# A change to a kernel

A Trainium2 kernel in raw Bass. Each change is traced through the code before it is run; then its result is given, and at the end why.

## The inputs

From the reference program:

~~~python
kernel_name = 'mk_lm_tower_d1_tok_ids768_r4_295233'
~~~

The reference program's inputs, by name, type and shape:

~~~text
x: int32 [32, 256]
mask_BS_i1_0: int32 [32, 256]
L0_tok_emb_word: float32 [8000, 192]
L0_tok_emb_pos: float32 [1024, 192]
L0_tok_emb_ln_s: float32 [192]
L0_tok_emb_ln_b: float32 [192]
L0_tok_Wq: float32 [4, 192, 192]
L0_tok_bq: float32 [4, 192]
L0_tok_Wk: float32 [4, 192, 192]
L0_tok_bk: float32 [4, 192]
L0_tok_Wv: float32 [4, 192, 192]
L0_tok_bv: float32 [4, 192]
L0_tok_Wo: float32 [4, 192, 192]
L0_tok_bo: float32 [4, 192]
L0_tok_ln1_s: float32 [4, 192]
L0_tok_ln1_b: float32 [4, 192]
L0_tok_W1: float32 [4, 192, 768]
L0_tok_b1: float32 [4, 768]
L0_tok_W2: float32 [4, 768, 192]
L0_tok_b2: float32 [4, 192]
L0_tok_ln2_s: float32 [4, 192]
L0_tok_ln2_b: float32 [4, 192]
L0_attn_W_attn: float32 [192, 576]
L0_attn_b_attn: float32 [576]
L0_attn_W_proj: float32 [192, 192]
L0_attn_b_proj: float32 [192]
L0_ffn_gate_weight: float32 [16, 192]
L0_ffn_Wg: float32 [16, 768, 192]
L0_ffn_Wu: float32 [16, 768, 192]
L0_ffn_Wd: float32 [16, 192, 768]
L0_ffn_Ws_g: float32 [384, 192]
L0_ffn_Ws_u: float32 [384, 192]
L0_ffn_Ws_d: float32 [192, 384]
~~~

## The kernel

This version passes the check below. Parts that the changes do not touch are left out, as marked.

~~~python
import numpy as np
import concourse.bass as bass
from concourse import mybir
from collections import namedtuple
from contextlib import ExitStack
F32 = mybir.dt.float32
BF16 = mybir.dt.bfloat16
I32 = mybir.dt.int32
ALU = mybir.AluOpType
ACT = mybir.ActivationFunctionType
AX = mybir.AxisListType.X
P = 128
D = 192
# ... lines 14 to 16 left out
S = 256
W = 64
T = S // P
FF = 768
FC = FF // P
FS = 384
FSC = FS // P
E = 16
NST = 2
# ... lines 26 to 29 left out
XROW = SIG0 + E
NEG_BAND = -1.0e30
NEG_KEY = -1.0e30
M_FLOOR = -4.0e9
SCALE = 0.25
ST = (0, 1)
BAND_COLS = [(0, 0, 192), (192, 64, 192)]
CAUSAL_Q = [(0, 0, 128), (128, 0, 256)]
CAUSAL_K = [(0, 0, 256), (256, 128, 128)]
SCOLS = 384
# ... lines 40 to 42 left out
TOK_BACK_LINKS = 6
MASK_LINKS = 1
# ... lines 45 to 50 stand in the diff
Turn = namedtuple("Turn", "s it pair wqk wv wb wf")
PROD = (6, 10, 13)
LEAD = 2
def constants():
    def cols(ranges, fn):
        m = np.zeros((P, SCOLS), np.float32)
        for t, (c, f0, w) in enumerate(ranges):
# ... lines 58 to 68 left out
    far = cols(BAND_COLS, lambda a, b: np.where((np.abs(a // W - b // W) <= 1) & (np.abs(a - b) > W), -NEG_BAND, 0.0))
# ... lines 70 to 84 left out
    before = same & (r[:, None] < r[None, :])
# ... lines 86 to 96 left out
def wait_apart(eng, sem, value, held, held_value):
    eng.lower_val(value)
    eng.wait_ge(held, held_value)
    eng.wait_ge(sem, value)
class Semaphores:
    def __init__(self, nc):
        self.nc, self.all = nc, []
    def __call__(self, name):
        self.all.append(self.nc.alloc_semaphore(name))
        return self.all[-1]
    def lift(self, sems):
        for s in sems:
            self.nc.sync.sem_inc(s, 1)
        self.nc.all_engine_barrier()
    def close(self):
        self.nc.clear_and_free_semaphores(self.all)
        self.nc.all_engine_barrier()
        self.all = []
class Phase:
    def __init__(self, sems, counts, tag, lifted):
        self.n, self.lifted = counts, lifted
        self.sem = {k: [sems(f"{tag}_{k}{s}") for s in ST] for k in counts}
        sems.lift([x for k in lifted for x in self.sem[k]])
    def value(self, key, it, k=None):
        n = self.n[key]
        return it * n + ((n if k is None else k) + (key in self.lifted))
    def wait(self, eng, key, s, it, k=None):
        assert k != 0 or key in self.lifted, key
        eng.wait_ge(self.sem[key][s], self.value(key, it, k))
    def wait_apart(self, eng, key, s, it, k, held, held_value):
        wait_apart(eng, self.sem[key][s], self.value(key, it, k), held, held_value)
    def inc(self, ins, key, s):
        ins.then_inc(self.sem[key][s], 16 if key in ("h_in", "am_in", "h_st", "x_st", "y_st", "s_st", "xp", "mr", "mT", "r_in") else 1)
def build(nc, a, out, B, L, V):
    ctx = ExitStack()
    with ctx:
        N = B * S
        NT = N // P
        PAIRS = B // NST
        NIT = L * PAIRS
        CAP = N // E * 2
        hbuf = nc.dram_tensor("hbuf", [(L + 1) * N + NST * S, D], F32, kind="Internal").ap()
        xs = nc.dram_tensor("xs", [N, XROW], F32, kind="Internal").ap()
# ... lines 140 to 274 stand in the diff
    NIT = L * PAIRS
    with ExitStack() as ctx:
        sb = lambda name, shape, dt: ctx.enter_context(nc.sbuf_tensor(name, shape, dt))
        sbs = lambda name, shape, dt: [sb(f"{name}{s}", shape, dt) for s in ST]
        sem = Semaphores(nc)
        banks = [ctx.enter_context(nc.psum_tensor(f"banks{s}", [P, 4, 512], F32)) for s in ST]
# ... lines 281 to 291 left out
        eye = sb("eye", [P, P], F32)
        eyeb = sb("eyeb", [P, P], BF16)
        maskf = sb("maskf", [P, 4, SCOLS], F32)
        maskb = sb("maskb", [P, 4, SCOLS], BF16)
        far = sb("far", [P, SCOLS + T], F32)
        rope = sb("rope", [P, T, 3, DH], F32)
        kb_i = sb("kb_i", [P, NT], I32)
        kb = sb("kb", [P, NT + T], F32)
        amc = sb("amc", [P, NT], F32)
        live = sb("live", [P, NT + T], F32)
        amp = sb("amp", [P, NT], F32)
        half = sb("half", [P, T], F32)
        hcur = sbs("hcur", [P, T, D], F32)
# ... lines 305 to 328 left out
        hout = sbs("hout", [P, T, D], F32)
        stt = sbs("stt", [P, T, 6], F32)
        mv = sbs("mv", [P, T, 2], F32)
        ve = sbs("ve", [P, T], F32)
# ... lines 333 to 338 stand in the diff
        sig = sbs("sig", [P, T, E], F32)
# ... lines 340 to 345 stand in the diff
            aT_ps=1, aT=1, wo_ps=1, var1=1, rstd1=1, h1=1, h1T_ps=1, h1T=1)
        ctx.callback(sem.close)
        layer_sems = Semaphores(nc)
        tok = Phase(layer_sems, dict(
# ... lines 350 to 355 stand in the diff
            for c in range(2):
                for t in range(T):
                    last = nc.tensor.transpose(dst[0:DC, c * S + t * P:c * S + (t + 1) * P],
                                               src[:, t, c * DC:(c + 1) * DC], eye[:])
            return last
        def pe_hidden_T(ph, pe, G, F, causal):
# ... lines 362 to 364 left out
            ph.wait(pe, "x0" if causal else "h_in", s, G.it)
# ... lines 366 to 429 left out
        def pe_products(ph, pe, K, g, kcols):
# ... lines 431 to 437 left out
            at = (g % 2) * S
# ... lines 439 to 478 left out
        def up_cols(ph, f):
            at = f * P if ph is tok else (f % 2) * FS + (f // 2) * P
# ... lines 481 to 701 left out
        class Chain:
            def __init__(self, ph, dve, turn, key):
                self.ph, self.dve, self.key, self.s, self.k = ph, dve, key, turn.s, 0
                self.base = turn.it * ph.n[key]
            def link(self, fn):
                if self.k:
                    self.wait()
                self.inc(fn())
            def inc(self, ins):
                self.k += 1
                ins.then_inc(self.ph.sem[self.key][self.s], 1)
            def wait(self):
                self.dve.wait_ge(self.ph.sem[self.key][self.s], self.base + self.k)
            def wait_apart(self, held, held_value):
                wait_apart(self.dve, self.ph.sem[self.key][self.s], self.base + self.k, held, held_value)
            def end(self):
                assert self.k == self.ph.n[self.key], (self.key, self.k)
# ... lines 719 to 798 left out
        def dve_row_max(ph, dve, F, p, qcols):
            s = F.s
            ph.wait(dve, "sc1", s, F.it, 2 * p + 2)
            src, at = banks[s][:, 2 * (p % 2):2 * (p % 2) + 2, :], slice(2 * p, 2 * p + 2)
# ... lines 803 to 838 left out
        def input_norm_begin(ph, dve, turn):
            ch = Chain(ph, dve, turn, "nl")
            ph.wait(dve, "h_in", turn.s, turn.it)
            norm_stats(ch, hcur[turn.s])
            norm_mean(ch)
            norm_var(ch, "var0", 1e-5)
# ... lines 845 to 851 stand in the diff
                dve_sums(ph, dve, bc, K, amp[:, bass.ds(K.pair * (NST * T) + s * T, T)])
                dve_divide(ph, dve, bc, K, True)
            if F:
# ... lines 855 to 860 stand in the diff
                bc.inc(nc.vector.tensor_tensor(flat_tok(h1[s]), bank[s][1][:, 0:2 * D], flat_tok(resid[s]), ALU.add))
                bc.wait()
# ... lines 863 to 868 left out
                bc.end()
            if G:
                ph.wait(dve, "qk", G.s, G.it)
                second = Chain(ph, dve, G, "sl")
# ... lines 873 to 878 stand in the diff
                ph.wait(dve, "w2_ps", b, B.it)
                ph.wait(dve, "hb2", b, B.it)
                ph.wait(dve, "h_st", b, B.it, 0)
                ph.inc(nc.vector.tensor_tensor(flat_tok(hout[b]), bank[1 - b][0][:, 0:2 * D], flat_tok(resid2[b]), ALU.add),
# ... lines 883 to 967 left out
        def pool_rstd(ph, pool, turn, var, done):
            s = turn.s
            ph.wait(pool, var, s, turn.it)
            ph.inc(nc.gpsimd.tensor_tensor(rstd[s][:], ve[s][:], half[:], ALU.pow), done, s)
        def pool_masks(ph, pool, F):
            s = F.s
            mc = Chain(ph, pool, F, "ml")
            ph.wait(pool, "am_in", s, F.it)
            ph.wait(pool, "h1", s, F.it, 0)
            mc.inc(nc.gpsimd.tensor_tensor(amb[s][:], far[:, 0:SCOLS], amb[s][:], ALU.mult))
# ... lines 978 to 986 stand in the diff
                pool.wait_ge(w_back, K.wb)
# ... lines 988 to 993 stand in the diff
            if F:
                input_rstd(ph, pool, F.s, F.it + 1)
            if K:
                pool_rstd(ph, pool, K, "var1", "rstd1")
        def sp_maxima(ph, sp, F, held, held_value):
# ... lines 999 to 1002 left out
            ph.wait_apart(sp, "mr", s, F.it, None, held, held_value)
            sp.wait_ge(held, held_value)
# ... lines 1005 to 1025 stand in the diff
                    turn(0, it, n, l))
            half_of(tok, eng, new(1, it + 2, 0), new(0, it + 2, 0), turn(1, it + 1, n + 1, l), turn(0, it + 1, n + 1, l),
                    turn(1, it, n, l))
            half_of(tok, eng, new(0, it + 3, 1), new(1, it + 2, 0), new(0, it + 2, 0), turn(1, it + 1, n + 1, l),
# ... lines 1030 to 1032 left out
        def causal_layer(eng, half_of, ph):
# ... lines 1034 to 1038 left out
            with eng.Fori(0, PAIRS - 2) as i:
                half_of(ph, eng, seq(0, i + 2), seq(1, i + 1), seq(0, i + 1), seq(1, i), seq(0, i))
                half_of(ph, eng, seq(1, i + 2), seq(0, i + 2), seq(1, i + 1), seq(0, i + 1), seq(1, i))
            n = PAIRS - 1
            half_of(ph, eng, None, seq(1, n), seq(0, n), seq(1, n - 1), seq(0, n - 1))
# ... lines 1044 to 1066 stand in the diff
                nc.vector.memset(stack[s][:, :, 1, :, DC + 1:DC + 3], -1.0).then_inc(c_ok, 1)
            nc.vector.memset(ve[0][:], 1.0).then_inc(c_ok, 1)
            nc.vector.memset(ve[1][:], 1.0).then_inc(c_ok, 1)
            for s in ST:
                nc.vector.memset(hTa[s][DC:DC + 1], 1.0)
# ... lines 1072 to 1097 stand in the diff
                    tok.wait_apart(sp, "h1", s, F.it, 0, c_in, 112)
                    rows = hbuf[bass.ds(F.it * (NST * S) + s * S, S), :]
                    tok.inc(sp.dma_start(resid[s][:], rows.rearrange("(t p) d -> p t d", p=P)), "r_in", s)
                def transposes(V, K):
# ... lines 1102 to 1104 left out
                    tok.wait_apart(sp, "stk", s, V.it, None, c_in, 112)
                    if K:
                        tok.wait(sp, "sc2", K.s, K.it)
                    sp.wait_ge(c_in, 112)
# ... lines 1109 to 1111 left out
                def load_masks(F):
                    tok.wait_apart(sp, "ms", F.s, F.it, None, c_in, 112)
                    load_am(F.pair + 1, F.s)
                def store(B):
                    s = B.s
                    tok.wait_apart(sp, "h2", s, B.it, None, c_in, 112)
                    rows = hbuf[bass.ds((B.it + PAIRS) * (NST * S) + s * S, S), :]
                    tok.inc(sp.dma_start(rows.rearrange("(t p) d -> p t d", p=P), hout[s][:]), "h_st", s)
                def load_qk(l):
                    sp.dma_start(wqk[:], a["wqkv"][bass.ds(l, 1), :, :, 0:2 * D].rearrange("o p c n -> (o p) c n")).then_inc(w_qk, 16)
                def load_v(l):
                    sp.dma_start(wv[:], a["wqkv"][bass.ds(l, 1), :, :, 2 * D:3 * D].rearrange("o p c n -> (o p) c n")).then_inc(w_v, 16)
                def load_back(l):
                    sp.dma_start(wo[:], a["wo"][bass.ds(l, 1)].rearrange("o p c n -> (o p) c n")).then_inc(w_back, 16)
                    sp.dma_start(vec[:], a["vec"][bass.ds(l, 1), 4 * D:7 * D].to_broadcast([P, 3 * D])).then_inc(w_back, 16)
                def load_ffn(l):
                    for dst, key in ((w1, "w1"), (w2, "w2")):
# ... lines 1129 to 1155 stand in the diff
                        tok.wait_apart(sp, "qk", 1, it + 1, None, c_in, 112)
                        load_qk(l + 1)
                    def next_v():
                        tok.wait_apart(sp, "v", 1, it + 1, None, c_in, 112)
                        load_v(l + 1)
# ... lines 1161 to 1168 stand in the diff
                    half(new(1, it + 2, 0), new(0, it + 2, 0), turn(1, it + 1, -1, l), turn(0, it + 1, n + 1, l),
                         turn(1, it, n, l))
                    half(new(0, it + 3, 1), new(1, it + 2, 0), new(0, it + 2, 0), turn(1, it + 1, n + 1, l),
                         turn(0, it + 1, n + 1, l), next_back)
                    half(new(1, it + 3, 1), new(0, it + 3, 1), new(1, it + 2, 0), new(0, it + 2, 0),
# ... lines 1174 to 1190 stand in the diff
                sp.wait_ge(w_v, 16 * (L + 1))
# ... lines 1192 to 1197 stand in the diff
                    sp.wait_ge(tok.sem["am_in"][s], 16 * (NIT + 1))
                    sp.wait_ge(tok.sem["xp"][s], 32 * NIT + 1)
                    sp.wait_ge(tok.sem["mr"][s], 16 * NIT)
                    sp.wait_ge(tok.sem["mT"][s], 16 * NIT)
# ... lines 1202 to 1217 stand in the diff
                token_layers(pe, tensor_token)
        layer_sems.close()
        car = Phase(sem, dict(
# ... lines 1221 to 1225 left out
        with nc.Block() as block:
            @block.sync
            def _(sp):
                sp.dma_start(gw[:], a["gw"]).then_inc(c_in, 16)
                def load_h(i, s):
                    rows = hbuf[bass.ds(i * (NST * S) + (L * N + s * S), S), :]
                    car.inc(sp.dma_start(hcur[s][:], rows.rearrange("(t p) d -> p t d", p=P)), "h_in", s)
                def sync_half(ph, sp, G, V, F, K, B):
                    if F:
# ... lines 1235 to 1237 left out
                        ph.wait_apart(sp, "h1", s, F.it, 0, c_in, 16 * 8)
                        rows = hbuf[bass.ds(F.it * (NST * S) + (L * N + s * S), S), :]
                        ph.inc(sp.dma_start(resid[s][:], rows.rearrange("(t p) d -> p t d", p=P)), "r_in", s)
                    if V:
# ... lines 1242 to 1244 left out
                        ph.wait_apart(sp, "stk", s, V.it, None, c_in, 16 * 8)
                        if K:
                            ph.wait(sp, "sc2", K.s, K.it)
                        sp.wait_ge(c_in, 16 * 8)
# ... lines 1249 to 1253 left out
                    if B:
                        s = B.s
                        rows = bass.ds(B.it * (NST * S) + s * S, S)
                        ph.wait(sp, "sig", s, B.it)
                        ph.inc(sp.dma_start(xs[rows, :].rearrange("(t p) d -> p t d", p=P), xr[s][:]), "x_st", s)
                        ph.wait_apart(sp, "sT", s, B.it, None, c_in, 16 * 8)
# ... lines 1260 to 1265 left out
                for s in ST:
                    for key, n in (("h_in", PAIRS + 1), ("x_st", PAIRS), ("s_st", PAIRS), ("y_st", PAIRS), ("xp", 2 * PAIRS),
                                   ("mr", PAIRS), ("mT", PAIRS), ("r_in", PAIRS)):
                        sp.wait_ge(car.sem[key][s], 16 * n + (key in car.lifted))
            @block.gpsimd
            def _(pool):
                for s in ST:
                    input_rstd(car, pool, s, 0)
                causal_layer(pool, pool_causal, car)
            @block.scalar
            def _(act):
                act.wait_ge(c_in, 16 * 8)
                causal_layer(act, scalar_causal, car)
            @block.vector
            def _(dve):
                dve.wait_ge(c_in, 16 * 8)
                for s in ST:
                    input_norm_begin(car, dve, Turn(s, 0, 0, None, None, None, None))
                    input_norm_end(car, dve, Turn(s, 0, 0, None, None, None, None))
                causal_layer(dve, vector_causal, car)
            @block.tensor
            def _(pe):
                pe.wait_ge(c_in, 16 * 8)
                causal_layer(pe, tensor_causal, car)
def route(nc, a, xs, sd, ids_d, out, N, CAP):
# ... lines 1291 to 1294 left out
    G = CAP // P
# ... lines 1296 to 1299 left out
    with ExitStack() as ctx:
        sem = Semaphores(nc)
# ... lines 1302 to 1304 left out
        before = sel("before", [P, P], F32)
# ... lines 1306 to 1331 left out
        sb = lambda name, shape, dt: ctx.enter_context(nc.sbuf_tensor("exp_" + name, shape, dt))
        eye = sb("eye_x", [P, P], F32)
# ... lines 1334 to 1360 left out
        chain, blk_in, blk_out, hl_ok, tr_ok, hlT_ok = (sem("s_chain"), sem("s_bin"), sem("s_bout"),
# ... lines 1362 to 1366 left out
        block = ctx.enter_context(nc.Block())
        @block.sync
        def _(sp):
# ... lines 1370 to 1399 left out
        def _(pool):
            def gather(i, u):
                wait_apart(pool, i_in[u], i * 16 + 16, eye_in, 16)
                for g in range(G):
                    pool.indirect_dma_start(xg[u][:, g, :], None, xs,
                                            bass.IndirectOffsetOnAxis(ap=idx[u][:, g:g + 1], axis=0)
                                            ).then_inc(g_in[u], 16)
            def scatter(i, u):
                if not (isinstance(i, int) and i * 2 + u == 0):
                    pool.wait_ge(y_st, (i * 2 + u) * (16 * G))
                for g in range(G):
                    if g % 2 == 0:
                        wait_apart(pool, y_ok, (i * 2 + u) * NX + (g // 2 + 2), eye_in, 16)
                    pool.indirect_dma_start(y_out, bass.IndirectOffsetOnAxis(ap=idx[u][:, g:g + 1], axis=0),
                                            yb[u][:, g, :], None, compute_op=ALU.add).then_inc(y_st, 16)
            pool.wait_ge(eye_in, 16)
            gather(0, 0)
            gather(0, 1)
            for u in U:
                scatter(0, u)
                gather(1, u)
            with pool.Fori(1, E // 2 - 1) as i:
                for u in U:
                    scatter(i, u)
                    gather(i + 1, u)
            for u in U:
                scatter(E // 2 - 1, u)
        @block.scalar
        def _(act):
            def read_xT(e):
                for k in range(1, NX, 2):
                    act.wait_ge(xT_ps, e * NX + k + 1)
                    nc.scalar.copy(xT[:, :, k * 2 * P:(k + 1) * 2 * P], ps_x[k % 2][:].rearrange("p (c n) -> p c n", c=2)
                                   ).then_inc(xT_s, 1)
            def gates(e):
                for k in range(NF):
                    act.wait_ge(g_ps, e * NF + k + 1)
                    act.wait_ge(hid_ok, e * NF + max(k, 1))
                    nc.scalar.activation(sg[k % 2][:], ps_g[k % 2][:], ACT.Silu).then_inc(sg_ok, 1)
            read_xT(0)
            with act.Fori(0, E // 2 - 1) as i:
                for u in U:
                    gates(i * 2 + u)
                    read_xT(i * 2 + (u + 1))
            gates(E - 2)
            read_xT(E - 1)
            gates(E - 1)
        @block.vector
        def _(dve):
# ... lines 1449 to 1468 left out
            def link(ins):
                n[0] += 1
                ins.then_inc(chain, 1)
                dve.wait_ge(chain, n[0])
# ... lines 1473 to 1583 left out
        def _(pe):
# ... lines 1585 to 1622 left out
            def gate_up(i, u):
# ... lines 1624 to 1627 left out
                def piece(n, c, top, start, stop):
# ... lines 1629 to 1635 left out
                    rows = slice(0, D64) if top else slice(D64, P)
# ... lines 1637 to 1654 left out
            def ids(j, u):
# ... lines 1656 to 1701 left out
def kernel(**inputs):
# ... lines 1703 to 1705 left out
    tok = {k[len("L0_tok_"):]: v for k, v in g.items() if k.startswith("L0_tok_")}
    B = g["x"].shape[0]
    L = tok["Wq"].shape[0]
    V = tok["emb_word"].shape[0]
# ... lines 1710 to 1744 left out
~~~

## The check

Each version is built for the chip and then run in the instruction-level simulator with its race detector on. The run must end, and the outputs must be finite and agree with the reference within bounds. A version can fail by a data race, a semaphore race, a deadlock, NaN or inf, wrong values, a read of memory that it has not written, or a refusal by the build. The simulator fills memory that was never written with NaN and refuses most reads of bytes that still belong to an earlier tile.

## Change 1, to the kernel above

~~~diff
--- before.py
+++ after.py
@@ -45,6 +45,9 @@
 FFN_LINKS = 3
 CAUSAL_BACK_LINKS = 5
 SCORE_LINKS = 1
+EMBED_LINKS = 4
+FIRST_LINKS = 15
+EMBED_AHEAD = 2
 NPAIR = 3
 UP_BEGIN = (0, 1, 2)
 UP_REST = (3, 4, 5)
@@ -140,135 +143,9 @@
         sd = nc.dram_tensor("sd", [E, N], F32, kind="Internal").ap()
         am_d = nc.dram_tensor("am_d", [B + NST, SCOLS], F32, kind="Internal").ap()
         ids_d = nc.dram_tensor("ids_d", [E, CAP], I32, kind="Internal").ap()
-        embed(nc, a, hbuf, am_d, B, V, (L + 1) * N)
-        tower(nc, a, hbuf, am_d, xs, sd, out, B, L)
+        tower(nc, a, hbuf, am_d, xs, sd, out, B, L, V)
         route(nc, a, xs, sd, ids_d, out, N, CAP)
-def embed(nc, a, hbuf, am_d, B, V, HROWS):
-    N = B * S
-    NT = N // P
-    G = 4
-    STEPS = NT // G
-    PAST = 2
-    MASK_LINKS = 15
-    with ExitStack() as ctx:
-        sb = lambda name, shape, dt: ctx.enter_context(nc.sbuf_tensor("emb_" + name, shape, dt))
-        sem = Semaphores(nc)
-        ids_raw = sb("ids_raw", [P, NT], I32)
-        idf = sb("idf", [P, NT], F32)
-        neg = sb("neg", [P, NT], F32)
-        ids = sb("ids", [P, NT], I32)
-        emb = sb("emb", [P, NT, D], F32)
-        pos = sb("pos", [P, T, D], F32)
-        lnw = sb("lnw", [P, 2 * D], F32)
-        st = [sb(f"st{u}", [P, G, 6], F32) for u in range(2)]
-        mv = [sb(f"mv{u}", [P, G, 2], F32) for u in range(2)]
-        ve = [sb(f"ve{u}", [P, G], F32) for u in range(2)]
-        half = sb("half", [P, G], F32)
-        rstd = [sb(f"rstd{u}", [P, G], F32) for u in range(2)]
-        z = [sb(f"z{u}", [P, G, D], F32) for u in range(2)]
-        mi = sb("mi", [B, S], I32)
-        PADW = S + 2 * W
-        mw = [sb("mw0", [B, PADW], F32), sb("mw1", [B, PADW], F32)]
-        in_sem, row_sem, mask_sem, am_st = sem("e_in"), sem("e_row"), sem("e_mask"), sem("e_amst")
-        ids_ok, gathered = sem("e_ids"), [sem(f"e_gath{g}") for g in range(STEPS)]
-        chain, var_ok, rstd_ok, z_ok, z_out, const_ok = (sem("e_chain"), sem("e_var"), sem("e_rstd"), sem("e_z"),
-                                                         [sem(f"e_zout{u}") for u in range(2)], sem("e_const"))
-        ctx.callback(sem.close)
-        block = ctx.enter_context(nc.Block())
-        @block.sync
-        def _(sp):
-            sp.dma_start(ids_raw[:], a["x"].rearrange("b (t p) -> p (b t)", p=P), allow_slow_non_contiguous=True).then_inc(in_sem, 16)
-            sp.dma_start(pos[:], a["emb_pos"].rearrange("(t p) d -> p t d", p=P)).then_inc(row_sem, 16)
-            sp.dma_start(lnw[:], a["emb_ln"].to_broadcast([P, 2 * D])).then_inc(row_sem, 16)
-            sp.dma_start(mi[:], a["mask"]).then_inc(mask_sem, 16)
-            sp.wait_ge(chain, MASK_LINKS)
-            for c, f0, w in BAND_COLS:
-                sp.dma_start(am_d[0:B, c:c + w], mw[0][:, f0:f0 + w]).then_inc(am_st, 16)
-                sp.dma_start(am_d[B:B + NST, c:c + w], mw[0][0:NST, f0:f0 + w]).then_inc(am_st, 16)
-            for g in range(STEPS):
-                sp.wait_ge(z_ok, g + 1)
-                rows = hbuf[g * G * P:(g + 1) * G * P, :]
-                sp.dma_start(rows.rearrange("(t p) d -> p t d", p=P), z[g % 2][:]).then_inc(z_out[g % 2], 16)
-                if g == 0:
-                    rows = hbuf[HROWS:HROWS + G * P, :]
-                    sp.dma_start(rows.rearrange("(t p) d -> p t d", p=P), z[0][:]).then_inc(z_out[0], 16)
-            for u in range(2):
-                sp.wait_ge(z_out[u], 16 * (STEPS // 2 + (u == 0)))
-            sp.wait_ge(am_st, 64)
-        @block.gpsimd
-        def _(pool):
-            nc.gpsimd.memset(half[:], -0.5).then_inc(const_ok, 1)
-            pool.wait_ge(ids_ok, 1)
-            for g in range(STEPS + PAST):
-                if g < STEPS:
-                    for t in range(g * G, (g + 1) * G):
-                        pool.indirect_dma_start(emb[:, t, :], None, a["emb_word"],
-                                                bass.IndirectOffsetOnAxis(ap=ids[:, t:t + 1], axis=0)
-                                                ).then_inc(gathered[g], 16)
-                if g == PAST:
-                    pool.wait_ge(const_ok, 1)
-                if g >= PAST:
-                    u = (g - PAST) % 2
-                    pool.wait_ge(var_ok, g - PAST + 1)
-                    nc.gpsimd.tensor_tensor(rstd[u][:], ve[u][:], half[:], ALU.pow).then_inc(rstd_ok, 1)
-        @block.vector
-        def _(dve):
-            n = [0]
-            def link(ins):
-                n[0] += 1
-                ins.then_inc(chain, 1)
-                dve.wait_ge(chain, n[0])
-            dve.wait_ge(in_sem, 16)
-            link(nc.vector.tensor_copy(idf[:], ids_raw[:]))
-            link(nc.vector.tensor_scalar(neg[:], idf[:], 0.0, float(V), ALU.is_lt, ALU.mult))
-            link(nc.vector.tensor_tensor(idf[:], idf[:], neg[:], ALU.add))
-            link(nc.vector.tensor_scalar(idf[:], idf[:], 0.0, float(V - 1), ALU.max, ALU.min))
-            nc.vector.tensor_copy(ids[:], idf[:]).then_inc(ids_ok, 1)
-            link(nc.vector.memset(mw[0][:], 0.0))
-            dve.wait_ge(mask_sem, 16)
-            link(nc.vector.tensor_scalar(mw[0][:, W:W + S], mi[:], 0, None, ALU.is_gt))
-            src = 0
-            for sh in (1, 2, 4, 8, 16, 32, 64):
-                width = PADW - sh
-                nc.vector.tensor_copy(mw[1 - src][:, width:PADW], mw[src][:, width:PADW])
-                link(nc.vector.tensor_tensor(mw[1 - src][:, 0:width], mw[src][:, 0:width],
-                                             mw[src][:, sh:sh + width], ALU.max))
-                src = 1 - src
-            link(nc.vector.tensor_tensor(mw[0][:, 0:S], mw[1][:, 0:S], mw[1][:, 1:S + 1], ALU.max))
-            link(nc.vector.tensor_scalar(mw[0][:, 0:S], mw[0][:, 0:S], -1.0, 1.0, ALU.mult, ALU.add))
-            assert n[0] == MASK_LINKS, n
-            dve.wait_ge(row_sem, 32)
-            def moments(g):
-                u, e = g % 2, emb[:, g * G:(g + 1) * G, :]
-                e4 = e.rearrange("p (c t) d -> p c t d", t=T)
-                dve.wait_ge(gathered[g], 16 * G)
-                link(nc.vector.tensor_tensor(e4, e4, pos[:].unsqueeze(1).to_broadcast([P, G // T, T, D]), ALU.add))
-                for t in range(G):
-                    last = nc.vector.bn_stats(st[u][:, t, :], e[:, t, :])
-                link(last)
-                for t in range(G):
-                    last = nc.vector.bn_aggr(mv[u][:, t, :], st[u][:, t, :])
-                link(last)
-                nc.vector.tensor_scalar(ve[u][:], mv[u][:, :, 1], 1e-12, None, ALU.add).then_inc(var_ok, 1)
-            def normalise(g):
-                u, e = g % 2, emb[:, g * G:(g + 1) * G, :]
-                for t in range(G):
-                    last = nc.vector.scalar_tensor_tensor(e[:, t, :], e[:, t, :], mv[u][:, t, 0:1], lnw[:, 0:D],
-                                                          ALU.subtract, ALU.mult)
-                link(last)
-                dve.wait_ge(rstd_ok, g + 1)
-                if g >= 2:
-                    dve.wait_ge(z_out[u], 16 * (g // 2 + (u == 0)))
-                for t in range(G):
-                    last = nc.vector.scalar_tensor_tensor(z[u][:, t, :], e[:, t, :], rstd[u][:, t:t + 1], lnw[:, D:2 * D],
-                                                          ALU.mult, ALU.add)
-                last.then_inc(z_ok, 1)
-            moments(0)
-            for g in range(STEPS):
-                if g + 1 < STEPS:
-                    moments(g + 1)
-                normalise(g)
-def tower(nc, a, hbuf, am_d, xs, sd, out, B, L):
+def tower(nc, a, hbuf, am_d, xs, sd, out, B, L, V):
     N = B * S
     NT = N // P
     PAIRS = B // NST
@@ -333,6 +210,21 @@
         rstd = sbs("rstd", [P, T], F32)
         shift = sbs("shift", [P, T], F32)
         zero = sb("zero", [P, 1], F32)
+        ids_raw = sb("ids_raw", [P, NT], I32)
+        idf = sb("idf", [P, NT], F32)
+        neg = sb("neg", [P, NT], F32)
+        ids = sb("ids", [P, NT + T], I32)
+        pos = sb("pos", [P, T, D], F32)
+        lnw = sb("lnw", [P, 2 * D], F32)
+        est = sbs("est", [P, T, 6], F32)
+        emv = sbs("emv", [P, T, 2], F32)
+        eve = sbs("eve", [P, T], F32)
+        erstd = sbs("erstd", [P, T], F32)
+        ring = sbs("ring", [P, T, D], F32)
+        now = sbs("now", [P, T], I32)
+        PADW = S + 2 * W
+        mi = sb("mi", [B, S], I32)
+        mw = [sb("mw0", [B, PADW], F32), sb("mw1", [B, PADW], F32)]
         spare = sbs("spare", [P, 2], F32)
         gw = sb("gw", [P, 2, E], F32)
         xr = sbs("xr", [P, T, XROW], F32)
@@ -340,6 +232,9 @@
         sT = sbs("sT", [E, S], F32)
         w_qk, w_v, w_back, w_ffn = sem("w_qk"), sem("w_v"), sem("w_back"), sem("w_ffn")
         c_in, c_ok, kb_ok, half_ok = sem("c_in"), sem("c_ok"), sem("kb_ok"), sem("half_ok")
+        ids_in, row_in, mask_in, am_st, ids_ok, first = (sem("ids_in"), sem("row_in"), sem("mask_in"), sem("am_st"), sem("ids_ok"),
+                                                         sem("first"))
+        gathered, z_ok, z_out = [[sem(f"{key}{s}") for s in ST] for key in ("gathered", "z_ok", "z_out")]
         common = dict(
             h_in=16, r_in=16, hT_ps=1, hT=1, qk_ps=2, v_ps=1, qk=2, v=1, stk=1, xp=32,
             qh=2, sc1=NH, mx=NH // 2, m=1, mr=16, mT=16, sc2=NH, p=NH, pv=NH, ot=1, otT_ps=2, att=1,
@@ -350,6 +245,7 @@
             common, tb=2, am_in=16, ms=1, ml=MASK_LINKS, hb2=1, w1_ps=FC, g=FC, w2_ps=1, r2=1, var2=1, rstd2=1, h2=1,
             h_st=16, sl=TOK_STACK_LINKS, fl=MAX_LINKS, bl=TOK_BACK_LINKS, b2=FFN_LINKS), "t",
             ("h1", "h1T", "r2", "h_st", "xp", "tb"))
+        em = Phase(layer_sems, dict(el=EMBED_LINKS, var=1, rstd=1, now=1), "e", ())
         flat_tok = lambda x: x[:].rearrange("p t d -> p (t d)")
         flat_pT = lambda s: pT[s][:].rearrange("p a b -> p (a b)")
         def pe_transposes(src, dst):
@@ -845,7 +741,42 @@
             ch.end()
         def input_norm_end(ph, dve, turn):
             norm_scale(Chain(ph, dve, turn, "nl"), turn.it, hcur[turn.s], h1[turn.s], "rstd0", "x0")
-        def vector_token(ph, dve, G, V, F, K, B):
+        def embed_rows(X):
+            return (hcur if isinstance(X.it, int) and X.it == 0 else ring)[X.s]
+        def embed_moments(dve, X):
+            s, x, ch = X.s, embed_rows(X), Chain(em, dve, X, "el")
+            dve.wait_ge(gathered[s], X.it * (16 * T) + 16 * T)
+            ch.inc(nc.vector.tensor_tensor(x[:], x[:], pos[:], ALU.add))
+            ch.wait()
+            for t in range(T):
+                last = nc.vector.bn_stats(est[s][:, t, :], x[:, t, :])
+            ch.inc(last)
+            ch.wait_apart(row_in, 32)
+            for t in range(T):
+                last = nc.vector.bn_aggr(emv[s][:, t, :], est[s][:, t, :])
+            ch.inc(last)
+            ch.wait()
+            em.inc(nc.vector.tensor_scalar(eve[s][:], emv[s][:, :, 1], 1e-12, None, ALU.add), "var", s)
+            return ch
+        def embed_normalise(dve, X, ch):
+            s, x = X.s, embed_rows(X)
+            for t in range(T):
+                last = nc.vector.scalar_tensor_tensor(x[:, t, :], x[:, t, :], emv[s][:, t, 0:1], lnw[:, 0:D],
+                                                      ALU.subtract, ALU.mult)
+            ch.inc(last)
+            em.wait(dve, "rstd", s, X.it)
+            ch.wait()
+            for t in range(T):
+                last = nc.vector.scalar_tensor_tensor(x[:, t, :], x[:, t, :], erstd[s][:, t:t + 1], lnw[:, D:2 * D],
+                                                      ALU.mult, ALU.add)
+            ch.end()
+            if x is hcur[s]:
+                last.then_inc(tok.sem["h_in"][s], 16)
+            else:
+                last.then_inc(z_ok[s], 1)
+        def vector_token(ph, dve, G, V, F, K, B, X=None):
+            if X and K:
+                ec = embed_moments(dve, X)
             if K:
                 s = K.s
                 bc = Chain(ph, dve, K, "bl")
@@ -855,6 +786,8 @@
                 dve_maxima(ph, dve, Chain(ph, dve, F, "fl"), F)
             if G:
                 dve_rest(ph, dve, G)
+            if X and K:
+                embed_normalise(dve, X, ec)
             if K:
                 ph.wait(dve, "wo_ps", s, K.it)
                 ph.wait(dve, "r_in", s, K.it)
@@ -873,6 +806,8 @@
                 dve_second(ph, dve, second, G)
                 second.end()
                 dve_stack(ph, dve, G, bass.ds(G.pair * (NST * T) + G.s * T, T))
+            if X and not K:
+                embed_normalise(dve, X, embed_moments(dve, X))
             if B:
                 b = B.s
                 fc = Chain(ph, dve, B, "b2")
@@ -978,9 +913,23 @@
             mc.wait()
             ph.inc(nc.gpsimd.tensor_tensor(mseq[s][:], maskf[:, 1, :], amb[s][:], ALU.add), "ms", s)
             mc.end()
-        def pool_token(ph, pool, G, V, F, K, B):
+        def pool_gather(pool, X):
+            s = X.s
+            if not (isinstance(X.it, int) and X.it < 2):
+                pool.wait_ge(z_out[s], X.it * 16 + 16)
+            em.inc(nc.gpsimd.tensor_copy(now[s][:], ids[:, bass.ds(X.it * (NST * T) + s * T, T)]), "now", s)
+            em.wait_apart(pool, "now", s, X.it, None, ids_ok, 1)
+            for t in range(T):
+                pool.indirect_dma_start(embed_rows(X)[:, t, :], None, a["emb_word"],
+                                        bass.IndirectOffsetOnAxis(ap=now[s][:, t:t + 1], axis=0)).then_inc(gathered[s], 16)
+        def pool_embed_rstd(pool, X):
+            em.wait(pool, "var", X.s, X.it)
+            em.inc(nc.gpsimd.tensor_tensor(erstd[X.s][:], eve[X.s][:], half[:], ALU.pow), "rstd", X.s)
+        def pool_token(ph, pool, G, V, F, K, B, X=None):
             if F:
                 pool_masks(ph, pool, F)
+            if X:
+                pool_embed_rstd(pool, X)
             if K:
                 s = K.s
                 pool_rstd(ph, pool, K, "var1", "rstd1")
@@ -988,6 +937,8 @@
                 ph.wait(pool, "h1", s, K.it)
                 ph.inc(nc.gpsimd.tensor_tensor(resid2[s][:], h1[s][:], B2.unsqueeze(1).to_broadcast([P, T, D]), ALU.add),
                        "hb2", s)
+            if X:
+                pool_gather(pool, embed_turn(1 - X.s, X.it + X.s))
             if B:
                 pool_rstd(ph, pool, B, "var2", "rstd2")
         def pool_causal(ph, pool, G, V, F, K, B):
@@ -1005,21 +956,34 @@
             ph.inc(sp.dma_start(qkT[s][DC + 1:DC + 3, 0:NH, :], mrT[s][0:2 * NH].rearrange("p t c -> p (t c)")), "mT", s)
         def turn(s, it, pair, layer):
             return Turn(s, it, pair, (layer + 1) * 16, (layer + 1) * 16, (layer + 1) * 32, (layer + 1) * 64)
-        def token_layers(eng, half_of):
-            half_of(tok, eng, turn(0, 0, 0, 0), None, None, None, None)
-            half_of(tok, eng, turn(1, 0, 0, 0), turn(0, 0, 0, 0), None, None, None)
-            half_of(tok, eng, turn(0, 1, 1, 0), turn(1, 0, 0, 0), turn(0, 0, 0, 0), None, None)
-            half_of(tok, eng, turn(1, 1, 1, 0), turn(0, 1, 1, 0), turn(1, 0, 0, 0), turn(0, 0, 0, 0), None)
-            with eng.Fori(0, L - 1) as l:
+        def embed_turn(s, it):
+            return Turn(s, it, None, None, None, None, None)
+        def token_layers(eng, half_of, embeds=False):
+            X = lambda s, it: (embed_turn(s, it + EMBED_AHEAD),) if embeds else ()
+            half_of(tok, eng, turn(0, 0, 0, 0), None, None, None, None, *X(0, 0))
+            half_of(tok, eng, turn(1, 0, 0, 0), turn(0, 0, 0, 0), None, None, None, *X(1, 0))
+            half_of(tok, eng, turn(0, 1, 1, 0), turn(1, 0, 0, 0), turn(0, 0, 0, 0), None, None, *X(0, 1))
+            half_of(tok, eng, turn(1, 1, 1, 0), turn(0, 1, 1, 0), turn(1, 0, 0, 0), turn(0, 0, 0, 0), None, *X(1, 1))
+            if embeds:
+                with eng.Fori(0, PAIRS - 2 - EMBED_AHEAD) as i:
+                    two_halves(eng, half_of, 0, i, X)
+                with eng.Fori(PAIRS - 2 - EMBED_AHEAD, PAIRS - 2) as i:
+                    two_halves(eng, half_of, 0, i)
+                layer_end(eng, half_of, 0, False)
+            with eng.Fori(1 if embeds else 0, L - 1) as l:
                 token_layer(eng, half_of, l, False)
             token_layer(eng, half_of, L - 1, True)
+        def two_halves(eng, half_of, l, i, X=lambda s, it: ()):
+            it = l * PAIRS + i
+            half_of(tok, eng, turn(0, it + 2, i + 2, l), turn(1, it + 1, i + 1, l), turn(0, it + 1, i + 1, l),
+                    turn(1, it, i, l), turn(0, it, i, l), *X(0, it + 2))
+            half_of(tok, eng, turn(1, it + 2, i + 2, l), turn(0, it + 2, i + 2, l), turn(1, it + 1, i + 1, l),
+                    turn(0, it + 1, i + 1, l), turn(1, it, i, l), *X(1, it + 2))
         def token_layer(eng, half_of, l, last):
             with eng.Fori(0, PAIRS - 2) as i:
-                it = l * PAIRS + i
-                half_of(tok, eng, turn(0, it + 2, i + 2, l), turn(1, it + 1, i + 1, l), turn(0, it + 1, i + 1, l),
-                        turn(1, it, i, l), turn(0, it, i, l))
-                half_of(tok, eng, turn(1, it + 2, i + 2, l), turn(0, it + 2, i + 2, l), turn(1, it + 1, i + 1, l),
-                        turn(0, it + 1, i + 1, l), turn(1, it, i, l))
+                two_halves(eng, half_of, l, i)
+            layer_end(eng, half_of, l, last)
+        def layer_end(eng, half_of, l, last):
             n, it = PAIRS - 2, l * PAIRS + (PAIRS - 2)
             new = lambda s, it, pair: None if last else turn(s, it, pair, l + 1)
             half_of(tok, eng, new(0, it + 2, 0), turn(1, it + 1, n + 1, l), turn(0, it + 1, n + 1, l), turn(1, it, n, l),
@@ -1044,23 +1008,37 @@
             half_of(ph, eng, None, None, seq(1, n), seq(0, n), seq(1, n - 1))
             half_of(ph, eng, None, None, None, seq(1, n), seq(0, n))
             half_of(ph, eng, None, None, None, None, seq(1, n))
-        def setup_dve(dve):
-            dve.wait_ge(c_in, 16 * 7)
-            nc.vector.tensor_copy(eyeb[:], eye[:]).then_inc(c_ok, 1)
-            nc.vector.tensor_copy(maskb[:], maskf[:]).then_inc(c_ok, 1)
-            nc.vector.memset(kb[:, NT:], 0.0).then_inc(c_ok, 1)
-            nc.vector.tensor_scalar(kb[:, 0:NT], kb_i[:], 0, -NEG_KEY, ALU.is_gt, ALU.mult).then_inc(kb_ok, 1)
-            nc.vector.memset(live[:, NT:], 1.0)
-            nc.vector.tensor_scalar(live[:, 0:NT], amc[:], -1.0, 1.0, ALU.mult, ALU.add)
-            nc.vector.tensor_tensor(amp[:].rearrange("p (b t) -> p b t", t=T), amc[:].rearrange("p (b t) -> p b t", t=T),
-                                    far[:, SCOLS:].unsqueeze(1).to_broadcast([P, NT // T, T]), ALU.mult)
-            dve.wait_ge(kb_ok, 1)
-            nc.vector.tensor_scalar(kb[:, 0:NT], kb[:, 0:NT], NEG_KEY, None, ALU.add).then_inc(c_ok, 1)
+        def first_dve(dve):
+            n = [0]
+            def link(ins):
+                n[0] += 1
+                ins.then_inc(first, 1)
+                dve.wait_ge(first, n[0])
+            dve.wait_ge(ids_in, 16)
+            nc.vector.memset(ids[:, NT:], 0)
+            link(nc.vector.tensor_copy(idf[:], ids_raw[:]))
+            link(nc.vector.tensor_scalar(neg[:], idf[:], 0.0, float(V), ALU.is_lt, ALU.mult))
+            link(nc.vector.tensor_tensor(idf[:], idf[:], neg[:], ALU.add))
+            link(nc.vector.tensor_scalar(idf[:], idf[:], 0.0, float(V - 1), ALU.max, ALU.min))
+            nc.vector.tensor_copy(ids[:, 0:NT], idf[:]).then_inc(ids_ok, 1)
+            link(nc.vector.memset(mw[0][:], 0.0))
+            dve.wait_ge(mask_in, 16)
+            link(nc.vector.tensor_scalar(mw[0][:, W:W + S], mi[:], 0, None, ALU.is_gt))
+            src = 0
+            for sh in (1, 2, 4, 8, 16, 32, 64):
+                width = PADW - sh
+                nc.vector.tensor_copy(mw[1 - src][:, width:PADW], mw[src][:, width:PADW])
+                link(nc.vector.tensor_tensor(mw[1 - src][:, 0:width], mw[src][:, 0:width],
+                                             mw[src][:, sh:sh + width], ALU.max))
+                src = 1 - src
+            link(nc.vector.tensor_tensor(mw[0][:, 0:S], mw[1][:, 0:S], mw[1][:, 1:S + 1], ALU.max))
+            link(nc.vector.tensor_scalar(mw[0][:, 0:S], mw[0][:, 0:S], -1.0, 1.0, ALU.mult, ALU.add))
+            assert n[0] == FIRST_LINKS, n
             for s in ST:
                 nc.vector.memset(vaug[s][:], 0.0)
                 nc.vector.memset(mrow[s][:], 0.0)
                 nc.vector.memset(stack[s][:, :, :, :, DC:], 0.0).then_inc(kb_ok, 1)
-            dve.wait_ge(kb_ok, 3)
+            dve.wait_ge(kb_ok, 2)
             for s in ST:
                 nc.vector.memset(vaug[s][:, :, :, DH:DH + 1], 1.0)
                 nc.vector.memset(stack[s][:, :, 0, :, DC:DC + 1], 1.0)
@@ -1072,26 +1050,61 @@
                 nc.vector.memset(hT[s][DC:DC + 1], 1.0)
             nc.vector.memset(zero[:], 0.0)
             nc.vector.memset(rstd[0][:], 1.0).then_inc(c_ok, 1)
+            dve.wait_ge(row_in, 32)
+        def setup_dve(dve):
+            dve.wait_ge(c_in, 16 * 7)
+            nc.vector.tensor_copy(eyeb[:], eye[:]).then_inc(c_ok, 1)
+            nc.vector.tensor_copy(maskb[:], maskf[:]).then_inc(c_ok, 1)
+            nc.vector.memset(kb[:, NT:], 0.0).then_inc(c_ok, 1)
+            nc.vector.tensor_scalar(kb[:, 0:NT], kb_i[:], 0, -NEG_KEY, ALU.is_gt, ALU.mult).then_inc(kb_ok, 1)
+            nc.vector.memset(live[:, NT:], 1.0)
+            nc.vector.tensor_scalar(live[:, 0:NT], amc[:], -1.0, 1.0, ALU.mult, ALU.add)
+            nc.vector.tensor_tensor(amp[:].rearrange("p (b t) -> p b t", t=T), amc[:].rearrange("p (b t) -> p b t", t=T),
+                                    far[:, SCOLS:].unsqueeze(1).to_broadcast([P, NT // T, T]), ALU.mult)
+            dve.wait_ge(kb_ok, 3)
+            nc.vector.tensor_scalar(kb[:, 0:NT], kb[:, 0:NT], NEG_KEY, None, ALU.add).then_inc(c_ok, 1)
             dve.wait_ge(c_ok, 9)
         with nc.Block() as block:
             @block.sync
             def _(sp):
+                sp.dma_start(ids_raw[:], a["x"].rearrange("b (t p) -> p (b t)", p=P), allow_slow_non_contiguous=True).then_inc(ids_in, 16)
+                sp.dma_start(mi[:], a["mask"]).then_inc(mask_in, 16)
+                sp.dma_start(pos[:], a["emb_pos"].rearrange("(t p) d -> p t d", p=P)).then_inc(row_in, 16)
+                sp.dma_start(lnw[:], a["emb_ln"].to_broadcast([P, 2 * D])).then_inc(row_in, 16)
                 sp.dma_start(eye[:], a["c_eye"]).then_inc(c_in, 16)
                 sp.dma_start(maskf[:], a["c_masks"].rearrange("m p c -> p m c")).then_inc(c_in, 16)
                 sp.dma_start(far[:], a["c_far"]).then_inc(c_in, 16)
                 sp.dma_start(rope[:], a["c_rope"]).then_inc(c_in, 16)
                 sp.dma_start(kb_i[:], a["mask"].rearrange("b (t p) -> p (b t)", p=P), allow_slow_non_contiguous=True).then_inc(c_in, 16)
-                for t in range(T):
-                    c = BAND_COLS[t][0] + t * P - BAND_COLS[t][1]
-                    sp.dma_start(amc[:].rearrange("p (b t) -> p b t", t=T)[:, :, t], am_d[0:B, c:c + P].rearrange("b p -> p b"),
-                                 allow_slow_non_contiguous=True).then_inc(c_in, 16)
+                def set_up():
+                    sp.wait_ge(first, FIRST_LINKS)
+                    for c, f0, w in BAND_COLS:
+                        sp.dma_start(am_d[0:B, c:c + w], mw[0][:, f0:f0 + w]).then_inc(am_st, 16)
+                        sp.dma_start(am_d[B:B + NST, c:c + w], mw[0][0:NST, f0:f0 + w]).then_inc(am_st, 16)
+                    sp.wait_ge(am_st, 64)
+                    for t in range(T):
+                        c = BAND_COLS[t][0] + t * P - BAND_COLS[t][1]
+                        sp.dma_start(amc[:].rearrange("p (b t) -> p b t", t=T)[:, :, t], am_d[0:B, c:c + P].rearrange("b p -> p b"),
+                                     allow_slow_non_contiguous=True).then_inc(c_in, 16)
                 def load_h(it_in, s):
                     rows = hbuf[bass.ds(it_in * (NST * S) + s * S, S), :]
                     tok.inc(sp.dma_start(hcur[s][:], rows.rearrange("(t p) d -> p t d", p=P)), "h_in", s)
                 def load_am(pair, s):
                     tok.inc(sp.dma_start(amb[s][:], am_d[bass.ds(pair * NST + s, 1), :].to_broadcast([P, SCOLS])), "am_in", s)
-                def load_hidden(G):
+                def first_rows(s):
+                    sp.wait_ge(tok.sem["h_in"][s], 16)
+                    for r in (0, (L + 1) * N):
+                        rows = hbuf[r + s * S:r + (s + 1) * S, :]
+                        sp.dma_start(rows.rearrange("(t p) d -> p t d", p=P), hcur[s][:]).then_inc(z_out[s], 16)
+                def store_rows(X):
+                    s = X.s
+                    wait_apart(sp, z_ok[s], X.it, c_in, 112)
+                    rows = hbuf[bass.ds(X.it * (NST * S) + s * S, S), :]
+                    sp.dma_start(rows.rearrange("(t p) d -> p t d", p=P), ring[s][:]).then_inc(z_out[s], 16)
+                def load_hidden(G, embedded):
                     tok.wait_apart(sp, "hT_ps", G.s, G.it, None, c_in, 112)
+                    if embedded:
+                        wait_apart(sp, z_out[G.s], G.it * 16 + 48, c_in, 112)
                     load_h(G.it + 1, G.s)
                 def load_residual(F):
                     s = F.s
@@ -1129,27 +1142,30 @@
                         sp.dma_start(dst[:], a[key][bass.ds(l, 1)].rearrange("o p c n -> (o p) c n")).then_inc(w_ffn, 16)
                     sp.dma_start(vec2[:], a["vec"][bass.ds(l, 1), 7 * D:9 * D].to_broadcast([P, 2 * D])).then_inc(w_ffn, 16)
                     sp.dma_start(b1[:], a["b1"][bass.ds(l, 1)].rearrange("o p n -> (o p) n")).then_inc(w_ffn, 16)
-                def half(G, V, F, K, B, load=None):
+                def half(G, V, F, K, B, load=None, embedded=False, X=None):
                     if F:
                         load_residual(F)
                     if V:
                         transposes(V, K)
                     if G:
-                        load_hidden(G)
+                        load_hidden(G, embedded)
                     if F:
                         sp_maxima(tok, sp, F, c_in, 112)
                         load_masks(F)
+                    if X:
+                        store_rows(X)
                     if load:
                         load()
                     if B:
                         store(B)
-                def layer(l, last):
-                    def two(i, load=None):
+                X = lambda s, it: embed_turn(s, it + EMBED_AHEAD)
+                def layer(l, last, embeds=False):
+                    def two(i, load=None, embedded=False, embed=False):
                         it = l * PAIRS + i
                         half(turn(0, it + 2, i + 2, l), turn(1, it + 1, i + 1, l), turn(0, it + 1, i + 1, l),
-                             turn(1, it, i, l), turn(0, it, i, l))
+                             turn(1, it, i, l), turn(0, it, i, l), None, embedded, X(0, it + 2) if embed else None)
                         half(turn(1, it + 2, i + 2, l), turn(0, it + 2, i + 2, l), turn(1, it + 1, i + 1, l),
-                             turn(0, it + 1, i + 1, l), turn(1, it, i, l), load)
+                             turn(0, it + 1, i + 1, l), turn(1, it, i, l), load, embedded, X(1, it + 2) if embed else None)
                     n, it = PAIRS - 2, l * PAIRS + (PAIRS - 2)
                     new = lambda s, it, pair: None if last else turn(s, it, pair, l + 1)
                     def next_qk():
@@ -1161,8 +1177,14 @@
                     def next_back():
                         tok.wait_apart(sp, "hb2", 1, it + 1, None, c_in, 112)
                         load_back(l + 1)
-                    with sp.Fori(0, PAIRS - 3) as i:
-                        two(i)
+                    if embeds:
+                        with sp.Fori(0, PAIRS - 2 - EMBED_AHEAD) as i:
+                            two(i, None, True, True)
+                        for i in range(PAIRS - 2 - EMBED_AHEAD, PAIRS - 3):
+                            two(i, None, True)
+                    else:
+                        with sp.Fori(0, PAIRS - 3) as i:
+                            two(i)
                     two(PAIRS - 3, next_qk)
                     half(new(0, it + 2, 0), turn(1, it + 1, n + 1, l), turn(0, it + 1, -1, l), turn(1, it, n, l),
                          turn(0, it, n, l), next_v)
@@ -1174,17 +1196,22 @@
                          turn(1, it + 1, n + 1, l))
                     load_ffn(l + 1)
                 load_qk(0)
+                load_v(0)
+                set_up()
                 for s in ST:
-                    load_h(0, s)
                     load_am(0, s)
-                load_v(0)
+                for s in ST:
+                    first_rows(s)
+                for s in ST:
+                    store_rows(embed_turn(s, 1))
                 load_back(0)
                 load_ffn(0)
-                half(turn(0, 0, 0, 0), None, None, None, None)
-                half(turn(1, 0, 0, 0), turn(0, 0, 0, 0), None, None, None)
-                half(turn(0, 1, 1, 0), turn(1, 0, 0, 0), turn(0, 0, 0, 0), None, None)
-                half(turn(1, 1, 1, 0), turn(0, 1, 1, 0), turn(1, 0, 0, 0), turn(0, 0, 0, 0), None)
-                with sp.Fori(0, L - 1) as l:
+                half(turn(0, 0, 0, 0), None, None, None, None, None, True, X(0, 0))
+                half(turn(1, 0, 0, 0), turn(0, 0, 0, 0), None, None, None, None, True, X(1, 0))
+                half(turn(0, 1, 1, 0), turn(1, 0, 0, 0), turn(0, 0, 0, 0), None, None, None, True, X(0, 1))
+                half(turn(1, 1, 1, 0), turn(0, 1, 1, 0), turn(1, 0, 0, 0), turn(0, 0, 0, 0), None, None, True, X(1, 1))
+                layer(0, False, True)
+                with sp.Fori(1, L - 1) as l:
                     layer(l, False)
                 layer(L - 1, True)
                 sp.wait_ge(w_qk, 16 * (L + 1))
@@ -1192,6 +1219,8 @@
                 sp.wait_ge(w_back, 32 * (L + 1))
                 sp.wait_ge(w_ffn, 64 * (L + 1))
                 for s in ST:
+                    sp.wait_ge(gathered[s], 16 * T * (PAIRS + 1 - s))
+                    sp.wait_ge(z_out[s], 16 * (PAIRS + 1))
                     sp.wait_ge(tok.sem["h_st"][s], 16 * NIT + 1)
                     sp.wait_ge(tok.sem["h_in"][s], 16 * (NIT + 1))
                     sp.wait_ge(tok.sem["r_in"][s], 16 * NIT)
@@ -1202,16 +1231,30 @@
             @block.gpsimd
             def _(pool):
                 nc.gpsimd.memset(half[:], -0.5).then_inc(half_ok, 1)
+                pool.wait_ge(ids_ok, 1)
+                for it in range(2):
+                    for s in ST:
+                        pool_gather(pool, embed_turn(s, it))
                 pool.wait_ge(half_ok, 1)
+                for it in range(2):
+                    for s in ST:
+                        pool_embed_rstd(pool, embed_turn(s, it))
+                pool_gather(pool, embed_turn(0, 2))
                 pool.wait_ge(c_ok, 9)
-                token_layers(pool, pool_token)
+                token_layers(pool, pool_token, True)
             @block.scalar
             def _(act):
                 token_layers(act, scalar_token)
             @block.vector
             def _(dve):
-                setup_dve(dve)
-                token_layers(dve, vector_token)
+                first_dve(dve)
+                for it in range(2):
+                    ec = [embed_moments(dve, embed_turn(s, it)) for s in ST]
+                    for s in ST:
+                        embed_normalise(dve, embed_turn(s, it), ec[s])
+                    if it == 0:
+                        setup_dve(dve)
+                token_layers(dve, vector_token, True)
             @block.tensor
             def _(pe):
                 pe.wait_ge(c_ok, 9)
~~~

### Trace

1. Hunks in order.
 - Constants `EMBED_LINKS = 4`, `FIRST_LINKS = 15`, `EMBED_AHEAD = 2`.
 - `embed` is removed; `tower` takes `V`.
 - New SBUF: `ids_raw, idf, neg, ids, pos, lnw, est, emv, eve, erstd, ring, now, mi, mw`.
 - New semaphores: `ids_in, row_in, mask_in, am_st, ids_ok, first`, two each of `gathered, z_ok, z_out`, and phase `em`.
 - DVE gains `embed_moments`/`embed_normalise`; Pool gains `pool_gather`/`pool_embed_rstd`.
 - The loops are split into `two_halves` and `layer_end`, with layer 0 peeled where embeddings run.
 - `setup_dve` splits into `first_dve` and the rest.
 - SP gains `set_up`, `first_rows`, `store_rows`, a wait in `load_hidden` and final waits.

2. Constants against the code. `first_dve` links: 3 further links after the first id copy (4), memset and `is_gt` (6), seven shifts (13), two final (15). `FIRST_LINKS` agrees. `el`: add, `bn_stats`, `bn_aggr`, subtract give 4. `c_ok`: 3 + 1 in `setup_dve`, the stack, `ve` and `rstd` increments as before, total 9 by the old text. `kb_ok`: two stack memsets, wait 2, then `kb`, wait 3; DVE itself issues them in that order.

3. Are setup inputs ready? `c_in` gets five constant loads plus two `amc` loads, 7 x 16 = 112. `set_up` waits `first` at 15, stores `am_d`, and waits `am_st` at 64 (4 x 16) before reading back. DVE reaches 15 without waiting on `c_in`, so no cycle forms. `pos` and `lnw` are covered by `dve.wait_ge(row_in, 32)`, the full total of two loads.

4. Do the DRAM rows exist before `load_hidden`? `first_rows` adds 32 to `z_out[s]`; `store_rows` adds 16 for each it. The load for G.it = 0 waits 48, the store of it = 1 included. G.it = 1 waits 64, adding it = 2, issued in the earlier half with `X(0, 0)`. A middle G.it = 5 waits 128 = 32 + 16 x 6, so it = 6 is stored. The last embedded load has G.it = PAIRS-2 and waits 16 x (PAIRS+1), exactly the whole total. `two(PAIRS - 3, next_qk)` has `embedded=False` and reads row PAIRS of the next layer. The same wait protects `hcur[s]`, which the two `first_rows` DMAs read. This closes.

5. Ring reuse and the tail. `pool_gather` for it >= 2 waits `z_out[s]` at 16*it + 16 = 32 + 16*(it-1), all stores through it-1. During the halves Pool gathers s = 1 for 2..PAIRS-1 and s = 0 for 3..PAIRS; with setup the counts are PAIRS and PAIRS+1, matching `16 * T * (PAIRS + 1 - s)`. The extra gather reads `ids[:, NT:NT + T]`, which the memset wrote as 0, before `ids_ok` on the same queue. In bounds.

6. Cycle between engines? In a steady half X(1,e), DVE first waits for gather (1,e), which Pool issued in half X(0,e) after that half's h1. Pool needs store (1,e-1), issued by SP one half before that. SP's `store_rows` waits `z_ok` from the current DVE half, which precedes K's tail. Pool's rstd comes after `pool_masks(F)`, whose h1 wait refers to the previous trip. No cycle appears in the printed lines.

7. `h_in`: `last.then_inc(tok.sem["h_in"][s], 16)` comes from DVE, then DMA loads add 16 each. The load of it = 1 waits for `hT_ps` of it = 0, so it cannot meet the wait for the first value. The final 16*(NIT+1) agrees. The Trainium skill says compute semaphores go by 1; nothing printed shows the builder refusing 16.

8. Who can meet the wait on `gathered[s]`? Pool setup runs `for it in range(2): for s in ST: pool_gather(...)`. The guard `if not (isinstance(X.it, int) and X.it < 2)` skips the only completion wait for it = 0 and 1. So for s = 0 Pool issues two gathers into `hcur[0]`, later two into `ring[0]`, all four incrementing `gathered[0]` by 16. Between them stand only `now` waits, which are compute increments, so they do not hold the later gathers until the earlier ones land.

9. DVE's `embed_moments` for it = 0 does `dve.wait_ge(gathered[s], X.it * (16 * T) + 16 * T)`, value 32, then reads `hcur[0]`. Up to 64 can be in flight. Example: the two it = 0 DMAs have posted 14 each (28), while the it = 1 DMAs post 2 each: sum 32. The wait passes though `hcur[0]` is incomplete. Is the order saved by the shared Pool queue? "DMA: Bandwidth & Descriptors" states that completion across the 16 engines is not ordered, and that two in-flight DMAs sharing one semaphore can satisfy a wait early. It asks for one semaphore per in-flight slot. The removed code had that: `[sem(f"e_gath{g}") for g in range(STEPS)]`, one per group, each waited at its full 64. That protection left with the block.

10. Does anything delay the it = 1 gathers until DVE has passed? Pool waits only for `ids_ok`, incremented early in `first_dve`; DVE then still does the mask links and memsets. So both gathers are normally outstanding or finished before the wait for 32 is even reached. On no path is the it = 1 increment ordered after that wait. At it >= 2 this cannot occur: the gather waits for `z_out`, which follows DVE's normalise of it-1.

11. `now[s]` at it = 1 is overwritten while gather it = 0 may still use it as offsets, again without a completion wait. The intervening `now[1]` copy must complete on all Q7 cores, including those generating descriptors, which orders the write after generation if offsets are read there. The Trainium skill does not say exactly when the offsets are read. A possible second fault, weaker than step 9.

12. Neighbours: `erstd` at it = 1 follows `var` 2, after DVE's normalise of it = 0 in program order with its rstd use already issued; `var` comes after chain waits behind those instructions. New Pool operands are all SBUF. Growth is about 10 KiB per partition plus NT-sized columns; the total cannot be formed.

13. Weighing: bookkeeping in rows, stores and tails agrees. The remaining fault is the wait for 32 on `gathered[s]`, which increments of two unordered gather groups can meet. It is present on every build of this schedule and stands in the first embedding step. The expected first failure is a semaphore race, with the `now` overwrite as a less certain data race.

Verdict before the run: it fails with a semaphore race (chance of passing: 17 in 100).

### Result

The version failed with a data race.

~~~text
RaceCondition: Single-core race (core 0)
WRITE(now0) without proper synchronization with prior op READ(now0) that updates gathered0 to 16, but this WRITE only waited on gathered0 >= 0.
Prior Instruction I-1350 :  PL DMACopy out=[dt.float32@hcur0_set:[[384, 128], [1, 192]]] in=[dt.float32@in_emb_word_set:[[192, 8000], [1, 192]], dt.int32@now0_set:[[2, 128], [1, 1]], R[Pool_last_index_1348]] queue=qPoolDynamic mode=Copy oob_is_err=True cce_op=AluOpType.bypass single_packet=False ant_dge_precooked=False  update:S[gathered0]+=16
Current Instruction I-1363 :  PL TensorCopy out=[dt.int32@now0_set:[[2, 128], [1, 2]]] in=[dt.int32@ids_set+4:[[66, 128], [1, 2]]]  update:S[e_now0]++1
~~~

## Trying a fix

Step 11 found this fault: I-1363 is the it = 1 copy into `now0`, and I-1350 the first it = 0 gather, bringing `gathered0` to 16. Pool waited for 0. Waiting for `16 * T` before that copy also orders the shared increments of steps 8 and 9.

~~~diff
--- before.py
+++ after.py
@@ -918,4 +918,6 @@
             if not (isinstance(X.it, int) and X.it < 2):
                 pool.wait_ge(z_out[s], X.it * 16 + 16)
+            elif X.it == 1:
+                pool.wait_ge(gathered[s], 16 * T)
             em.inc(nc.gpsimd.tensor_copy(now[s][:], ids[:, bass.ds(X.it * (NST * T) + s * T, T)]), "now", s)
             em.wait_apart(pool, "now", s, X.it, None, ids_ok, 1)
~~~

At it = 1 Pool now waits for 32, the full total of both it = 0 gathers, before it rewrites `now[s]` or adds to `gathered[s]`. DVE's wait for 32 then counts increments that precede the later ones. From it = 2 on, `z_out` follows `z_ok` and DVE's wait on `gathered`. Pool already holds `ids_ok`, so no cycle forms. The remaining risk is a second fault in the peeled loops, which the first race hid. Chance of passing: 77 in 100.

The patched version passed the check.

The run confirms that a Pool wait for `gathered[s]` at `16 * T` before the it = 1 copy removes the reported race, though the patched version was not run on a chip. It cures the overwrite by order. It gives up the overlap of the it = 0 and it = 1 gathers of one `s`. The same line also orders the shared `gathered[s]` increments, but no run tested that point alone.

## Why change 1 failed

The deciding rule comes from the message: an indirect DMA's read of its offsets counts as finished only through the DMA's semaphore increment. A wait for the copy that fills the offset buffer does not supply that. Before the change the gathers in `embed` read `ids[:, t:t + 1]`, and `ids` was written once, so they reused no offset buffer. After it the copy into `now[s]` at it = 1 rewrites the offsets of the it = 0 gathers, and the guard in `pool_gather` skips the wait there.

Whether a chip is harmed by this overwrite is unclear: the wait for the `now[1]` copy sits between the two operations, and nothing printed settles when the indirect DMA reads its offsets.

The trace in hindsight. Step 11 named the exact overwrite but called it "A possible second fault, weaker than step 9", and step 13 ranked it behind the semaphore race. It leaned on the `now[1]` copy to order the write. The printed code shows that the gather's only completion signal is `.then_inc(gathered[s], 16)` and that Pool does not wait on it. The overwrite also sits early in Pool's own setup.

Step 8 rightly named the completion wait that the guard skips, and step 9 compared semaphores with the old `embed`. It missed that the old gathers took their offsets straight from `ids`.

Step 9's early pass at 32 on the shared `gathered[s]` is supported by "DMA: Bandwidth & Descriptors", but no run showed it: the check stopped at the overwrite. The patched version does not have it. The it = 1 increments now come after Pool's wait for the full 32 of it = 0, so they are ordered after the increments that DVE's wait counts. One semaphore can serve both groups then, and the final total of `PAIRS + 1 - s` groups stands.

To carry over. When a change stages the offsets of an indirect DMA in a reused buffer, check that each rewrite is ordered after the completion of the DMA that read it, as by a wait on its completion semaphore, including first trips where a guard skips the wait. The rewriting engine may make that wait itself, or be ordered after another engine's wait, as `z_out` orders it here from it = 2 on.
